# A change to a kernel

A Trainium2 kernel in Tile. Each change is traced through the code before it is run; then its result is given, and at the end why.

## The inputs

From the reference program:

~~~python
kernel_name = 'mk_sandwich_d2_jaxref_r8_0720e9'
~~~

The reference program's inputs, by name, type and shape:

~~~text
L0_attn_h: float32 [2, 512, 256]
L0_attn_wq: float32 [2048, 256]
L0_attn_bq: float32 [2048]
L0_attn_wk: float32 [2048, 256]
L0_attn_bk: float32 [2048]
L0_attn_wv: float32 [2048, 256]
L0_attn_bv: float32 [2048]
L0_attn_wo: float32 [256, 2048]
L0_attn_bo: float32 [256]
L0_attn_ln_g: float32 [256]
L0_attn_ln_b: float32 [256]
L0_ffn_gate_W_packed: int32 [2048, 128]
L0_ffn_gate_scales: float32 [2048, 8]
L0_ffn_up_W_packed: int32 [2048, 128]
L0_ffn_up_scales: float32 [2048, 8]
L0_ffn_down_W_packed: int32 [256, 1024]
L0_ffn_down_scales: float32 [256, 64]
L1_attn_W_qkv: float32 [768, 256]
L1_attn_W_out: float32 [256, 256]
L1_ffn_lut: float32 [16]
L1_ffn_gate_idx: int32 [688, 256]
L1_ffn_up_idx: int32 [688, 256]
L1_ffn_down_idx: int32 [256, 688]
~~~

## The kernel

This version passes the check below. Parts that the changes do not touch are left out, as marked.

~~~python
import math
from collections import deque
from contextlib import ExitStack
import concourse.bass as bass
import concourse.tile as tile
from concourse import mybir
from concourse._compat import with_exitstack
from concourse.masks import make_identity
F32 = mybir.dt.float32
I32 = mybir.dt.int32
F8 = mybir.dt.float8e4
U8 = mybir.dt.uint8
SIGN = 0x80808080 - (1 << 32)
REST3 = 0x1C1C1C1C
AF = mybir.ActivationFunctionType
ALU = mybir.AluOpType
P = 128
B = 2
S = 512
D = 256
NT = S // P
NK = D // P
NH = 16
HG = 2
NG = NH // HG
DK = 128
MLP = 2048
UNIT = 512
NU = MLP // UNIT
HT = 2
TU = HT * P
NUNIT = B * NT // HT
TURNED = [P, 4, NK, HT, 32]
INTER = 688
NO = -(-INTER // P)
EPS = 1e-5
EPS_LIN = 1e-9
NEG = -1e30
WARM = 9
REST = INTER - (NO - 1) * P
class Times:
    def __init__(self):
        self.seen = {}
        self.floor = {}
    @staticmethod
    def part(ap):
        size = ap.free_nbytes() // ap.free_size()
        lo = ap.offset % ap.ap[0][0]
        hi = lo + sum((n - 1) * step for step, n in tuple(ap.ap)[1:]) + 1
        return ap.name, lo * size, hi * size
    @staticmethod
    def on_chip(a):
        return hasattr(a, "rearrange") and hasattr(a, "space") and bass.MemoryType.DRAM not in str(a.space)
    def written(self, *aps):
        last = 0.0
        for ap in aps:
            name, lo, hi = self.part(ap)
            for a, b, end, write, _ in self.seen.get(name, ()):
                if write and a < hi and lo < b:
                    last = max(last, end)
        return last
    def start(self, who, outs, ins):
        at = 0.0
        for ap in (*outs, *ins):
            name, lo, hi = self.part(ap)
            at = max(at, self.floor.get(name, 0.0))
            for a, b, end, write, by in self.seen.get(name, ()):
                if by != who and a < hi and lo < b and (write or any(ap is o for o in outs)):
                    at = max(at, end + 0.12)
        return at
    def add(self, who, end, outs, ins):
        for aps, write in ((outs, True), (ins, False)):
            for ap in aps:
                name, lo, hi = self.part(ap)
                seen = self.seen.setdefault(name, [])
                seen.append((lo, hi, end, write, who))
                if len(seen) > 64:
                    del seen[:32]
    def end(self, name):
        return max((e for _, _, e, _, _ in self.seen.get(name, ())), default=0.0)
class Engine:
    def __init__(self, who, engine, times):
        self.who, self.engine, self.times = who, engine, times
        self.busy, self.fills, self.filling, self.table = 0.0, deque(), False, None
        self.spans = deque(maxlen=8)
        self.other = None
    def cost(self, name, n, more, psum):
        if self.who == "DVE":
            if n <= 4:
                return 0.15
            return {
                "tensor_scalar": 0.17 + n / (960 if psum else 1950),
                "copy_predicated": 0.19 + n / 960,
                "scalar_tensor_tensor": 0.2 + n / 940,
# ... lines 95 to 97 left out
                "transpose": 0.06 + n / 1000,
            }.get(name, 0.15 + n / 960)
        if self.who == "ACT":
            func = more.get("func")
            table = {AF.Exp: 1, AF.Gelu_apprx_tanh: 2, AF.Silu: 3}.get(func, self.table)
            load = 1.28 if table != self.table else 0.0
            self.table = table
            return load + 0.2 + n / 1000 + 0.1 * ("accum_out" in more)
        if n <= 4:
            return 0.57 if more.get("pow") else 0.25
        return 0.05 + n / 420
    def fill(self, until):
        self.filling = True
        while self.fills:
            us, reads, write = self.fills[0]
            if self.busy + us > until or (reads is not None and self.times.written(reads) > self.busy):
                break
            self.fills.popleft()
            write()
        self.filling = False
    def flush(self):
        self.filling = True
        while self.fills:
            self.fills.popleft()[2]()
        self.filling = False
    def __getattr__(self, name):
        write = getattr(self.engine, name)
        def written(*args, **more):
            out = args[0] if args else more["out"]
            outs = [a for a in (out, more.get("accum_out")) if Times.on_chip(a)]
            ins = [
                a
                for a in (*args[1:], *(a for k, a in more.items() if k not in ("out", "accum_out")))
                if Times.on_chip(a)
            ]
            start = self.times.start(self.who, outs, ins)
            if name == "dma_start":
                self.busy = max(self.busy, start) + (0.8 if len(outs) + len(ins) == 2 else 0.45)
                self.times.add("DMA", self.busy + 3.4, outs, ins)
                return write(*args, **more)
            if self.fills and not self.filling:
                self.fill(start - 0.1)
            start = max(start, self.busy)
            psum = any("PS" in str(a.space) for a in (*outs, *ins))
            if self.other and not psum and name in Engine.HELD:
                for a, b in self.other.spans:
                    if a <= start < b:
                        start = b
            kind = dict(more)
            if name == "activation":
                kind["func"] = args[2]
            if ALU.pow in args:
                kind["pow"] = True
            n = max(math.prod(a.shape[1:]) for a in (*outs, *ins))
            self.busy = start + self.cost(name, n, kind, psum)
            self.spans.append((start, self.busy))
            self.times.add(self.who, self.busy, outs, ins)
            return write(*args, **more)
        return written
    HELD = ("tensor_scalar", "tensor_tensor", "scalar_tensor_tensor", "copy_predicated", "tensor_mul", "tensor_add")
# ... lines 158 to 183 left out
):
    nc = tc.nc
    ctx.enter_context(tc.manual_schedule())
    const = ctx.enter_context(tc.tile_pool(name="const", bufs=1))
    acts = ctx.enter_context(tc.tile_pool(name="acts", bufs=4))
    small = ctx.enter_context(tc.tile_pool(name="small", bufs=6))
    fw = ctx.enter_context(tc.tile_pool(name="fw", bufs=1))
    w1 = ctx.enter_context(tc.tile_pool(name="w1", bufs=1))
    fh = ctx.enter_context(tc.tile_pool(name="fh", bufs=2))
    psum = ctx.enter_context(tc.tile_pool(name="psum", bufs=2, space=bass.MemoryType.PSUM))
    times = Times()
    vector, scalar = Engine("DVE", nc.vector, times), Engine("ACT", nc.scalar, times)
    pool, sync = Engine("POOL", nc.gpsimd, times), Engine("SP", nc.sync, times)
    vector.other = pool
    banks = {}
    def bank(tag):
        tile = psum.tile([P, 512], F32, tag=tag, name=f"ps_{tag}")
        used = banks.setdefault(tag, deque(maxlen=2))
        if len(used) == 2:
            times.floor[tile.name] = times.end(used[0])
        used.append(tile.name)
        return tile
    now = [0.0]
    chains = []
    behind = deque()
    def begin(chain, delay=0.0):
        chains.append([now[0] + delay, chain])
    def poll():
        while True:
            due = [c for c in chains if c[0] <= now[0]]
            if not due:
                return
            c = min(due, key=lambda c: c[0])
            wait = next(c[1], None)
            if wait is None:
                chains.remove(c)
            else:
                c[0] = now[0] + wait
    def catch_up():
        if behind:
            behind.popleft()()
    def finish_chains():
        while chains:
            now[0] = max(now[0], min(c[0] for c in chains))
            poll()
    def matmul(out, lhsT, rhs, start, stop, **more):
        nc.tensor.matmul(out, lhsT=lhsT, rhs=rhs, start=start, stop=stop, **more)
        now[0] = max(now[0], times.start("PE", [out], [lhsT, rhs]))
        now[0] += (math.prod(rhs.shape[1:]) / 0.6 + 5) / 1e3
        times.add("PE", now[0], [out], [lhsT, rhs])
    def transpose(out, in_):
        nc.tensor.transpose(out, in_, ident)
        now[0] = max(now[0], times.start("PE", [out], [in_])) + 0.11
        times.add("PE", now[0], [out], [in_])
    def until(*aps):
        return max(0.0, times.written(*aps) - now[0])
    x0 = [const.tile([P, NT, D], F32, name=f"x0_{b}") for b in range(B)]
    cols_sb = const.tile([P, 3 * NH + 2 * NK], F32, name="cols_sb")
    for t in range(NT):
        sync.dma_start(out=x0[0][:, t, :], in_=x[0][t * P : (t + 1) * P, :])
    sync.dma_start(out=cols_sb, in_=cols)
    cos_sb = const.tile([P, S], F32, name="cos_sb")
    sin_sb = const.tile([P, S], F32, name="sin_sb")
    bo_sb = const.tile([P, D], F32, name="bo_sb")
    lut_sb = const.tile([P, 16], F32, name="lut_sb")
    def col(kind, i):
        at = {"q": 0, "k": NH, "v": 2 * NH, "g": 3 * NH, "b": 3 * NH + NK}[kind] + i
        return cols_sb[:, at : at + 1]
    FULL = NO - 1
    wg = w1.tile([P, NK, FULL * P + 64 + REST], F32, name="wg")
    wu = w1.tile([P, NK, FULL * P], F32, name="wu")
    wd = w1.tile([P, NO, D], F32, name="wd")
    differ = const.tile([P, 8], I32, name="differ")
    mhalf = const.tile([P, NT], F32, name="mhalf")
    pool.memset(wu[:, 1, :P], 1.0)
    pool.memset(mhalf, -0.5)
    scalar.activation(small.tile([P, 1], F32, tag="ve", name="early"), mhalf[:, :1], AF.Identity)
    ident = const.tile([P, P], F32, name="ident")
    make_identity(nc, ident)
    mask = const.tile([P, S], F32, name="mask")
    def half(t, u):
        return t[:, HT * (u % 2) : HT * (u % 2) + HT, :]
    xs = [half(x0[u // 2], u) for u in range(NUNIT)]
    def chunk(t, kc):
        return t[:, :, kc].rearrange("p a j t -> p j a t")
    def stats(y, eps):
        st = small.tile([P, 6], F32, tag="st", name="st")
        mv = small.tile([P, 2], F32, tag="mv", name="mv")
        vector.bn_stats(st, y)
        vector.bn_aggr(mv, st)
        ve = small.tile([P, 1], F32, tag="ve", name="ve")
        pool.tensor_scalar(ve, mv[:, 1:2], eps, None, ALU.add)
        rstd = small.tile([P, 1], F32, tag="rstd", name="rstd")
        pool.tensor_tensor(rstd, ve, mhalf[:, :1], ALU.pow)
        shift = small.tile([P, 1], F32, tag="shift", name="shift")
        pool.tensor_scalar(shift, mv[:, 0:1], rstd, -1.0, ALU.mult, ALU.mult)
        return rstd, shift
    def add_scaled(x, y, rstd):
        vector.scalar_tensor_tensor(x, y, rstd, x, ALU.mult, ALU.add)
    def norms(u, y, stage, to, eps=EPS, strided=False):
        x = [xs[u][:, j, :] for j in range(HT)]
        first = [stats(t, eps) for t in y]
        second = []
        for j in range(HT):
            yield until(first[j][0])
            add_scaled(x[j], y[j], first[j][0])
            second.append(stats(x[j], EPS))
        n = acts.tile([P, HT, D], F32, tag="ln", name=f"ln{stage}_{u}")
        by_blocks = (u, stage) != (NUNIT - 1, 3)
        for j in range(HT):
            rstd, shift = second[j]
            yield until(rstd, shift)
            to_n, from_x = n[:, j, :], x[j]
            if not by_blocks:
                to_n = to_n.rearrange("p (k f c) -> p k f c", k=NK, c=4)
                from_x = from_x.rearrange(
                    "p (c f k) -> p k f c" if strided else "p (k c f) -> p k f c", k=NK, c=4
                )
            elif strided:
                to_n = to_n.rearrange("p (k m) -> p k m", k=NK)
                from_x = from_x.rearrange("p (m k) -> p k m", k=NK)
            scalar.activation(to_n, from_x, AF.Identity, bias=shift, scale=rstd)
        yield until(n)
        if by_blocks:
            tr = acts.tile([P, 4, NK, HT, 32], F32, tag="ln", name=f"tr{stage}_{u}")
            for j in range(HT):
                vector.transpose(
                    tr[:, :, :, j, :], n[:, j, :].rearrange("p (k c f) -> p c k f", k=NK, c=4)
                )
            for a in range(4):
                sync.dma_start(
                    out=to[:, a].rearrange("p k j t -> p (k j t)"),
                    in_=tr[32 * a : 32 * a + 32].rearrange("f c k j t -> f c (k j t)"),
                )
        else:
            pt = bank("t")
            for kc in range(NK):
                for j in range(HT):
                    transpose(
                        pt[:, kc * TU + j * P : kc * TU + (j + 1) * P],
                        n[:, j, kc * P : (kc + 1) * P],
                    )
            for kc in range(NK):
                scalar.copy(
                    to[:, :, kc].rearrange("p a j t -> p j a t"),
                    pt[:, kc * TU : (kc + 1) * TU].rearrange("p (j a t) -> p j a t", j=HT, a=4),
                )
        for j in range(HT):
            scalar.activation(x[j], x[j], AF.Identity, bias=first[j][1])
        yield until(to)
    terms = deque()
    def look_up_in(scratch, pieces):
        n = [to.shape[-1] for _, to in pieces]
        ix = [scratch[:, 3 + j % 2, : n[j]].bitcast(I32) for j in range(len(pieces))]
        def fetch(j):
            if j < len(pieces):
                sync.dma_start(out=ix[j], in_=pieces[j][0])
        fetch(0)
        def term(j, i):
            if i == 2:
                fetch(j + 1)
            to = pieces[j][1]
            e = to if i == 0 else scratch[:, i % 3, : n[j]]
            vector.tensor_scalar(
                e, ix[j], float(i), lut_sb[:, i : i + 1], ALU.is_equal, ALU.mult
            )
            if i:
                pool.tensor_add(to, to, e)
        terms.extend(lambda j=j, i=i: term(j, i) for j in range(len(pieces)) for i in range(16))
    def select_in(scratch, pieces):
        n = [to.shape[-1] for _, to in pieces]
        ix = [scratch[j % 2][:, : n[j]].bitcast(I32) for j in range(len(pieces))]
        words = lut_sb.bitcast(I32)
        def fetch(j):
            if j < len(pieces):
                sync.dma_start(out=ix[j], in_=pieces[j][0])
        def piece(j):
            to = pieces[j][1].bitcast(I32)
            m0, m1, m2, *s = (t[:, : n[j]].bitcast(I32) for t in scratch[2:])
            m3 = ix[j]
            def mask(m, bit):
                return lambda: vector.tensor_scalar(m, ix[j], 1 << bit, None, ALU.bitwise_and)
            def pair(t, i):
                return lambda: vector.tensor_scalar(
                    t,
                    m0,
                    differ[:, i : i + 1],
                    words[:, 2 * i : 2 * i + 1],
                    ALU.bitwise_and,
                    ALU.bitwise_xor,
                )
            def pick(t, m, other):
                return lambda: vector.copy_predicated(t, m, other)
            def first():
                fetch(j + 1)
                vector.tensor_scalar(
                    m0, ix[j], 31, 31, ALU.logical_shift_left, ALU.arith_shift_right
                )
            steps = [
                first, mask(m1, 1), pair(to, 0), pair(s[0], 1), pick(to, m1, s[0]),
                mask(m2, 2), pair(s[0], 2), pair(s[1], 3), pick(s[0], m1, s[1]), pick(to, m2, s[0]),
                mask(m3, 3), pair(s[0], 4), pair(s[1], 5), pick(s[0], m1, s[1]),
                pair(s[1], 6), pair(s[2], 7), pick(s[1], m1, s[2]), pick(s[0], m2, s[1]),
                pick(to, m3, s[0]),
# ... lines 388 to 390 left out
            return [
                (one if i in picks else two, None if i else ix[j], step) for i, step in enumerate(steps)
            ]
        fetch(0)
        for j in range(len(pieces)):
            vector.fills.extend(piece(j))
    def look_up(n):
        for _ in range(min(n, len(terms))):
            terms.popleft()()
    wg_u, wu_u, wd_u = [], [], []
    xT1 = [None] * NUNIT
    with ExitStack() as at:
        wp = at.enter_context(tc.tile_pool(name="wp", bufs=2))
        vp = at.enter_context(tc.tile_pool(name="vp", bufs=2))
        qk = at.enter_context(tc.tile_pool(name="qk", bufs=2))
        pr = at.enter_context(tc.tile_pool(name="pr", bufs=2))
        ac = at.enter_context(tc.tile_pool(name="ac", bufs=1))
        dq = at.enter_context(tc.tile_pool(name="dq", bufs=1))
        wts = {}
        def load(name, gg, part=None):
            if gg >= B * NG:
                return
            src = {"q": wq, "k": wk, "v": wv, "o": wo}[name]
            if not part:
                shape = {"o": [P, HG, D], "v": [P, NK, HG * DK]}.get(name, [P, HG, NK, DK])
                wts[name, gg] = wp.tile(shape, F32, tag=f"w{name}", name=f"w{name}_{gg}")
            if part is None:
                sync.dma_start(out=wts[name, gg], in_=src[gg % NG])
            else:
                sync.dma_start(out=wts[name, gg][:, part], in_=src[gg % NG][:, part])
        first, second = slice(0, TU), slice(TU, S)
        load("q", 0, 0)
        sync.dma_start(out=sin_sb[:, first], in_=sin[:, first])
        load("k", 0, 0)
        sync.dma_start(out=cos_sb[:, first], in_=cos[:, first])
        sync.dma_start(out=sin_sb[:, second], in_=sin[:, second])
        sync.dma_start(out=cos_sb[:, second], in_=cos[:, second])
        load("v", 0)
        load("q", 0, 1)
        load("k", 0, 1)
        load("v", 1)
        sync.dma_start(out=lut_sb, in_=lut.to_broadcast([P, 16]))
        load("q", 1)
        load("k", 1)
        load("o", 0)
        sync.dma_start(out=bo_sb, in_=bo.to_broadcast([P, D]))
        sync.dma_start(out=x0[1], in_=x[1].rearrange("(t p) d -> p t d", p=P))
        warm = bank("o")
        def warm_up(n):
            for _ in range(n):
                nc.tensor.matmul(warm[:, :P], lhsT=wu[:, 1, :P], rhs=wu[:, 1, :P], start=True, stop=True)
        warm_up(WARM)
        xTv = [ac.tile([P, NK, S], F32, name=f"xTv_{b}") for b in range(B)]
        xT0 = [
            ac.tile([P, NK, S] if b == 0 else [P, 4, NK, NT, 32], F32, name=f"xT0_{b}") for b in range(B)
        ]
        acc = ac.tile([P, NT, D], F32, name="h")
        turned = ac.tile([P, 4, 13, 32], F32, name="turned")
        pool.memset(mask, 0.0)
        vector.memset(turned, 0.0)
        holder = [None]
        def first_norms(b, wait):
            n = [
                acts.tile([P, HT, D], F32, tag="ln", name=f"n0_{b}_{j}") for j in range(NT // HT)
            ]
            st = small.tile([P, NT, 6], F32, tag="st0", name="st0", bufs=2)
            mv = small.tile([P, NT, 2], F32, tag="mv0", name="mv0", bufs=2)
            ve = small.tile([P, 2, NT], F32, tag="ve0", name="ve0", bufs=2)
            rstd = small.tile([P, 2, NT], F32, tag="rstd0", name="rstd0", bufs=2)
            shift = small.tile([P, 2, NT], F32, tag="shift0", name="shift0", bufs=2)
            def factors(k, ts, scale, more):
                vector.tensor_scalar(
                    ve[:, k, ts], mv[:, ts, 1], scale, more, ALU.mult, ALU.add
                )
                pool.tensor_tensor(rstd[:, k, ts], ve[:, k, ts], mhalf[:, ts], ALU.pow)
            def shifted(k, ts):
                vector.scalar_tensor_tensor(
                    shift[:, k, ts], mv[:, ts, 0], -1.0, rstd[:, k, ts], ALU.mult, ALU.mult
                )
            def norm(k, t, to):
                scalar.activation(
                    to,
                    x0[b][:, t, :],
                    AF.Identity,
                    bias=shift[:, k, t : t + 1],
                    scale=rstd[:, k, t : t + 1],
                )
            def finished(t):
                shifted(0, slice(t, t + 1))
                norm(0, t, n[t // HT][:, t % HT, :])
            def statistics(t):
                vector.bn_stats(st[:, t, :], x0[b][:, t, :])
            def variance(t):
                vector.bn_aggr(mv[:, t, :], st[:, t, :])
            def factor(t):
                factors(0, slice(t, t + 1), 1.0 + EPS, EPS * EPS)
            def spread(t):
                return (
                    n[t // HT][:, t % HT, :].rearrange("p (k f c) -> p k f c", k=NK, c=4),
                    x0[b][:, t, :].rearrange("p (k c f) -> p k f c", k=NK, c=4),
                )
            def centred(t):
                to, x = spread(t)
                vector.tensor_scalar(
                    to,
                    x,
                    mv[:, t, 0:1],
                    rstd[:, 0, t : t + 1],
                    ALU.subtract,
                    ALU.mult,
                )
            def turn(pt, kc, t):
                transpose(pt, n[t // HT][:, t % HT, kc * P : (kc + 1) * P])
            def affine(engine, to, pt, kc):
                if engine is scalar:
                    scalar.activation(to, pt, AF.Identity, bias=col("b", kc), scale=col("g", kc))
                else:
                    vector.tensor_scalar(to, pt, col("g", kc), col("b", kc), ALU.mult, ALU.add)
            if wait:
# ... lines 510 to 533 left out
                for kc in range(NK):
                    x = xT0[b][:, :, kc].rearrange("p a j t -> p a (j t)")
                    affine(scalar, x, x, kc)
                    yield wait
            else:
                minus = wu[:, 0, :P]
                scalar.mul(minus, ident, -1.0)
                def diagonal(t):
                    scalar.activation(
                        wu[:, 0, (t + 1) * P : (t + 2) * P],
                        minus,
                        AF.Identity,
                        scale=rstd[:, 0, t : t + 1],
                    )
# ... lines 548 to 553 left out
                for t in range(HT):
                    diagonal(t)
                quarters = [[bank(tag) for _ in range(NK)] for tag in "ts"]
                for t in range(HT):
                    for kc in range(NK):
                        matmul(
                            quarters[0][kc][:, t * P : (t + 1) * P],
                            n[0][:, t, kc * P : (kc + 1) * P],
                            wu[:, 0, (t + 1) * P : (t + 2) * P],
                            True,
                            True,
                        )
                centred(2)
# ... lines 567 to 580 left out
            for kc in range(NK):
                (scalar.copy if kc or wait else pool.tensor_copy)(
                    xTv[b][:, kc, :].rearrange("p (t a j) -> p t j a", t=NT, j=4),
                    xT0[b][:, kc, :].rearrange("p (t j a) -> p t j a", t=NT, j=4)
                    if b == 0
                    else xT0[b][:, :, kc].rearrange("p j t a -> p t j a"),
                )
            yield 30.0
            while holder[0] is not None:
                yield 4.0
            holder[0] = b
            every = slice(0, NT)
            factors(1, every, 1.0, EPS)
            yield 2.0
# ... lines 595 to 602 left out
        def dequantised(packed, scales, u, name, w):
            cs = slice(u * UNIT, (u + 1) * UNIT)
            pk = dq.tile([P, UNIT], I32, tag="pk", name=f"pk_{name}{u}")
            sync.dma_start(out=pk, in_=packed[:, cs])
            sc = dq.tile([P, UNIT], F32, tag="sc", name=f"sc_{name}{u}")
            if name == "d":
                sync.dma_start(
                    out=sc, in_=scales[:, cs].unsqueeze(1).to_broadcast([8, P // 8, UNIT])
                )
            else:
                for half in range(2):
                    sync.dma_start(
                        out=sc[64 * half : 64 * half + 64],
                        in_=scales[4 * half : 4 * half + 4, cs]
                        .unsqueeze(0)
                        .to_broadcast([P // 8, 4, UNIT]),
                    )
            p8 = dq.tile([P, UNIT], U8, tag="p8", name="p8")
            c8 = dq.tile([P, 2, UNIT], U8, tag="c8", name="c8")
            t8 = dq.tile([P, UNIT], U8, tag="t8", name="t8")
# ... lines 623 to 638 left out
            def values():
                vector.scalar_tensor_tensor(
                    w,
                    c8.bitcast(F8),
                    64.0,
                    sc.unsqueeze(1).to_broadcast([P, 2, UNIT]),
                    ALU.mult,
                    ALU.mult,
                )
            behind.extend([lambda: scalar.copy(p8, pk), bits, values])
        jobs = deque()
        for u in range(NU):
            for src, sc, name, to in ((gate_p, gate_s, "g", wg_u), (up_p, up_s, "u", wu_u)):
                w = fw.tile([P, 2, UNIT], F32, name=f"w{name}{u}")
                jobs.append((src, sc, u, name, w))
                to.append(w)
        for u in range(NU):
            w = fw.tile([P, 2, UNIT], F32, name=f"wd{u}")
            jobs.append((down_p, down_s, u, "d", w))
            wd_u.append(w)
        scratch = fh.tile([P, 5, wg.shape[-1]], F32, tag="hT", name="scratch", bufs=1)
        look_up_in(scratch, [(gate_i[:, kc, :], wg[:, kc, :]) for kc in range(NK)])
        words = lut_sb.bitcast(I32).rearrange("p (i j) -> p i j", j=2)
        p_at = [0, 128, 384, 768]
        scale = 1.0 / math.sqrt(DK)
        NS = B * NH
        qT, kT, vs, pT, ps_p, yb = {}, {}, {}, {}, {}, {}
        sums, rs = {}, {}
        def inverted(i):
            rs[i] = small.tile([P, NT], F32, tag="rs", name="rs")
            vector.reciprocal(rs[i], sums[i])
        def project(*args):
            for _ in projection(*args):
                pass
        def projection(kind, i, tag="mm"):
# ... lines 674 to 677 left out
            a = qk.tile([P, S], F32, tag="ra", name="ra")
            r = qk.tile([P, S], F32, tag="rr", name="rr")
            to = qk.tile([P, S], F32, tag=f"T{kind}", name=f"{kind}T")
            lo, hi = slice(0, 64), slice(64, 128)
            for cs in [slice(0, TU), slice(TU, S)] if i == 0 else [slice(0, S)]:
                ps = bank(tag)
                for kc in range(NK):
                    matmul(
                        ps[:, cs],
                        w[:, hh, kc, :],
                        chunk(xT0[b], kc) if b else xT0[b][:, kc, cs],
                        kc == 0,
                        kc == NK - 1,
                    )
                yield
                def by_scalar():
                    scalar.activation(a[:, cs], ps[:, cs], AF.Identity, bias=bias)
                    pool.tensor_mul(a[:, cs], a[:, cs], cos_sb[:, cs])
                first_half = i == 0 and cs.start == 0
                if i and (kind == "k") == (i > 1):
                    by_scalar()
                elif not first_half:
                    vector.scalar_tensor_tensor(
                        a[:, cs], ps[:, cs], bias, cos_sb[:, cs], ALU.add, ALU.mult
                    )
                vector.scalar_tensor_tensor(
                    r[lo, cs], ps[hi, cs], bias[hi], sin_sb[hi, cs], ALU.add, ALU.mult
                )
                vector.scalar_tensor_tensor(
                    r[hi, cs], ps[lo, cs], bias[lo], sin_sb[lo, cs], ALU.add, ALU.mult
                )
                if first_half:
                    by_scalar()
            if (kind, i) == ("k", 1):
                inverted(0)
            (pool if i > 1 or kind == "q" else vector).tensor_add(to, a, r)
            (qT if kind == "q" else kT)[i] = to
        def values(gg, pair, tag="mm"):
            b = gg // NG
            if pair == 0:
                vs[gg] = vp.tile([P, NT, HG * DK], F32, tag="v", name=f"v_{gg}")
            ps = bank(tag)
            for j in range(2):
                t = 2 * pair + j
                for kc in range(NK):
                    matmul(
                        ps[:, j * TU : (j + 1) * TU],
                        xTv[b][:, kc, t * P : (t + 1) * P],
                        wts["v", gg][:, kc, :],
                        kc == 0,
                        kc == NK - 1,
                    )
            scalar.copy(vs[gg][:, 2 * pair : 2 * pair + 2, :].rearrange("p t d -> p (t d)"), ps)
        def scores(i, it, ps):
            p, mn = ps_p[i]
            n = (it + 1) * P
            vector.tensor_tensor_reduce(
                out=p[:, p_at[it] : p_at[it] + n],
                in0=ps,
                in1=mask[:, S - n :],
                scale=-scale,
                scalar=3e38,
                op0=ALU.add,
                op1=ALU.min,
                accum_out=mn[:, it : it + 1],
            )
        def score_matmul(i, it, ps):
            n = (it + 1) * P
            matmul(ps, qT[i][:, it * P : n], kT[i][:, :n], True, True)
        def exps(i, it):
            p, mn = ps_p[i]
            pi = p[:, p_at[it] : p_at[it] + (it + 1) * P]
            scalar.activation(
                pi,
                pi,
                AF.Exp,
                bias=mn[:, it : it + 1],
                scale=-1.0,
                accum_out=sums[i][:, it : it + 1],
            )
        def turned_p(i):
            p, _ = ps_p.pop(i)
            for it in reversed(range(NT)):
                n = it + 1
                vector.transpose(
                    turned[:, :, 3 * it : 3 * it + n, :].rearrange("p j t b -> p t j b"),
                    p[:, p_at[it] : p_at[it] + n * P].rearrange("p (t j a) -> p t j a", t=n, j=4),
                )
            pT[i] = pr.tile([P, 4, 13, 32], F32, tag="pT", name="pT", bufs=1)
            for j in range(4):
                sync.dma_start(
                    out=pT[i][:, j].rearrange("p t b -> p (t b)"),
                    in_=turned[32 * j : 32 * j + 32].rearrange("a j t b -> a j (t b)"),
                )
        oT = {}
        def attended(i):
            gg, hh = divmod(i, HG)
            po = bank("t")
            for jt in range(NT):
                matmul(
                    po[:, jt * P :],
                    vs[gg][:, jt, hh * DK : (hh + 1) * DK],
                    pT[i][:, :, 4 * jt : 10 + jt : 3, :].rearrange("p i t b -> p t i b"),
                    jt == 0,
                    jt == NT - 1,
                )
            oT[i] = vp.tile([P, S], F32, tag="oT", name="oT")
            scalar.activation(oT[i], po, AF.Identity, bias=col("v", i % NH))
        def projected_out(i):
            b, h = divmod(i, NH)
            gg, hh = divmod(i, HG)
            if h == 0:
                yb[b] = [bank("o") for _ in range(NT // 2)]
            for t in range(NT):
                matmul(
# ... lines 793 to 796 left out
                    h == NH - 1,
                    skip_group_check=True,
                )
        def attention_sums(b):
            for t2 in range(NT // 2):
                h = acc[:, 2 * t2 : 2 * t2 + 2, :].rearrange("p t d -> p (t d)")
                vector.tensor_add(h, h, yb[b][t2])
        def after_attention(b):
            yield 0.5
            for u in (2 * b, 2 * b + 1):
                xT1[u] = late.get("lw", acts).tile(
                    TURNED, F32, tag="xT1", name=f"xT1_{u}", bufs=2
                )
                y = [half(acc, u)[:, j, :] for j in range(HT)]
                yield from norms(u, y, 1, xT1[u], strided=True)
            holder[0] = None
        hT1 = {}
        def ffn_hidden(u):
            if u % 2 == 0:
                hT1[u] = fh.tile([P, MLP // P, TU], F32, tag="hT", name=f"hT_{u}", bufs=1)
            else:
                hT1[u] = late["lw"].tile([P, MLP // P, TU], F32, tag="hTb", name=f"hT_{u}")
            nc_u = UNIT // P
            for c2 in range(0, MLP // P, 2):
                pg, pu = bank("mm"), bank("s")
                for ps, ws in ((pg, wg_u), (pu, wu_u)):
                    if ps is pu:
                        yield
                    for j in range(2):
                        q, r = divmod(c2 + j, nc_u)
                        for kc in range(NK):
                            matmul(
                                ps[:, j * TU : (j + 1) * TU],
                                ws[q][:, kc, r * P : (r + 1) * P],
                                chunk(xT1[u], kc),
# ... lines 832 to 834 left out
                ge = fh.tile([P, 2 * TU], F32, tag="ge", name="ge")
# ... lines 836 to 840 left out
        def ffn_out(u):
            po = bank("o")
            for t in range(HT):
                for c in range(MLP // P):
# ... lines 845 to 856 left out
        def after_ffn(u, po):
            xT2[u] = late["lp"].tile(TURNED, F32, tag="xT2", name=f"xT2_{u}", bufs=1)
            yield from norms(u, [po[:, j * D : (j + 1) * D] for j in range(HT)], 2, xT2[u])
            yield from linear_attention(u)
        xT2, late = {}, {}
        def slot(i):
# ... lines 863 to 879 left out
            if i == NH + 1:
                flat = [
                    [t.rearrange("p k c -> p (k c)") for t in (up_i, wu)],
                    [t[0].rearrange("p k s -> p (k s)") for t in (xT0, xTv)],
                ]
                parts = [[t[:, at : at + TU] for at in range(0, t.shape[-1], TU)] for t in flat[1]]
                select_in(
                    parts[0] + parts[1],
                    [tuple(t[:, at : at + TU] for t in flat[0]) for at in range(0, NK * FULL * P, TU)],
                )
            now_in, done = i < NS, not (jobs or behind)
            if now_in:
                ps_p[i] = (
                    pr.tile([P, 1280], F32, tag="p", name="p"),
                    small.tile([P, NT], F32, tag="mn", name="mn"),
                )
                sums[i] = small.tile([P, NT], F32, tag="sm", name="sm")
                s3 = bank("s")
                score_matmul(i, 3, s3)
                scores(i, 3, s3)
                s2 = bank("s")
                score_matmul(i, 2, s2[:, :384])
                score_matmul(i, 0, s2[:, 384:])
                scores(i, 2, s2[:, :384])
                exps(i, 3)
                scores(i, 0, s2[:, 384:])
                s1 = bank("t")
                score_matmul(i, 1, s1[:, :256])
                scores(i, 1, s1[:, :256])
# ... lines 909 to 912 left out
            if i < NS - 2:
                look_up(i > 0)
            else:
                assert not terms
            for kind in "qk":
# ... lines 918 to 928 left out
            if now_in:
                p, _ = ps_p[i]
                for it in reversed(range(NT)):
                    pi = p[:, p_at[it] : p_at[it] + (it + 1) * P]
                    scalar.mul(pi, pi, rs[i][:, it : it + 1])
            if 2 <= i < NS + 2:
                projected_out(i - 2)
# ... lines 936 to 938 left out
                values(1, 1, "t")
            if i in (1, 2):
                ahead = projection("q", i + 2)
                next(ahead)
            if 1 <= i < NS + 1:
                attended(i - 1)
            if i == 0:
                values(1, 0)
            if now_in:
                turned_p(i)
            if i in (1, 2):
                next(ahead, None)
            poll()
            if i < NS - HG:
                if i > 1:
                    values(i // 2 + 1, odd)
            elif i <= NS:
                next(main)
                next(main)
            poll()
            if i < NS - 2:
                look_up(done)
            catch_up()
        pair = projection("q", 0), projection("k", 0, "o")
        next(pair[0])
        begin(first, next(first))
        pool.affine_select(
            out=mask,
            in_=mask,
            compare_op=ALU.is_ge,
            fill=NEG,
            base=S - P,
            pattern=[[-1, S]],
            channel_multiplier=1,
        )
        next(pair[1])
        for step in (*pair, *pair):
            next(step, None)
        values(0, 0, "t")
        project("q", 1, "o")
        begin(first_norms(1, 1.0), 45.0)
        main = ffn_hidden(0)
        for i in range(NS + 2):
            slot(i)
        attention_sums(1)
        begin(after_attention(1))
    lw = late["lw"] = ctx.enter_context(tc.tile_pool(name="lw", bufs=1))
    lp = late["lp"] = ctx.enter_context(tc.tile_pool(name="lp", bufs=2))
    gp = ctx.enter_context(tc.tile_pool(name="gp", bufs=2))
    ones = lw.tile([P, TU], F32, name="ones")
    pool.memset(ones, 1.0)
    wqkv_sb = lw.tile([P, NK, 3 * D], F32, name="wqkv_sb")
    sync.dma_start(out=wqkv_sb, in_=wqkv)
    wout_sb = lw.tile([P, NK, D], F32, name="wout_sb")
    sync.dma_start(out=wout_sb, in_=wout)
    carry = {}
    scratch = lw.tile([P, 8, 2 * D], F32, name="scratch2")
    vector.flush()
    select_in(
        [scratch[:, j] for j in range(8)],
        [
            tuple(t[:, o : o + 2, :].rearrange("p o d -> p (o d)") for t in (down_i, wd))
            for o in range(0, NO, 2)
        ],
    )
    def linear_attention(u):
        def flat(t):
            return t.rearrange("p k t -> p (k t)")
        def project(part, tag):
            ps = bank(tag)
            for ch in range(NK):
                for kc in range(NK):
                    matmul(
                        ps[:, ch * TU : (ch + 1) * TU],
                        wqkv_sb[:, kc, part * D + ch * P : part * D + (ch + 1) * P],
                        chunk(xT2[u], kc),
                        kc == 0,
                        kc == NK - 1,
                    )
            return ps
        def of(name, bufs=1):
            return lp.tile([P, NK, TU], F32, tag=name, name=f"{name}_{u}", bufs=bufs)
        k, q, v, ek, eq = of("k"), of("q"), of("v"), of("ek"), of("eq")
        last = u == NUNIT - 1
        for part, e, f in ((1, ek, k), (0, eq, q)):
            ps = project(part, "mm")
            scalar.activation(flat(e), ps, AF.Relu, scale=-1.0)
            scalar.activation(flat(f), ps, AF.Relu)
            if last:
                scalar.activation(e, e, AF.Exp, scale=-1.0)
                vector.tensor_scalar(e, e, -1.0, 1.0, ALU.add, ALU.add)
                pool.tensor_add(f, f, e)
            else:
                yield until(f)
        ps = project(2, "s")
        scalar.copy(flat(v), ps)
        if not last:
            for e in (ek, eq):
# ... lines 1037 to 1043 left out
        def running_sum(to, of_):
            for ch in range(NK):
                before = carry[to is kvs, u - 1][:, ch, TU - 1 :] if u % 2 else 0.0
                vector.tensor_tensor_scan(
                    to[:, ch, :], ones, of_[:, ch, :], before, ALU.mult, ALU.add
                )
            carry[to is kvs, u] = to
# ... lines 1051 to 1060 left out
        for ch in range(NK):
            for t in range(HT):
                part = ch, slice(t * P, (t + 1) * P)
                vector.reciprocal(den[:, *part], den[:, *part])
                pool.tensor_mul(lT[:, *part], v[:, *part], den[:, *part])
                yield 0.3
        yield until(lT)
        po = bank("t" if last else "o")
        for t in range(HT):
            for ch in range(NK):
# ... lines 1071 to 1078 left out
        t = gp.tile(TURNED, F32, tag="xT3", name=f"xT3_{u}", bufs=4)
# ... lines 1080 to 1082 left out
    hT2 = [lw.tile([P, NO, TU], F32, name=f"hT2_{j}") for j in range(2)]
    for t in hT2:
        pool.memset(t[:, FULL, :], 0.0)
    def silu_hidden(u):
        hT = hT2[u % 2]
        def product(ps, at, w, cols):
            for kc in range(NK):
                matmul(
                    ps[: cols.stop - cols.start, at : at + TU],
                    w[:, kc, cols],
                    chunk(xT3[u], kc),
                    kc == 0,
                    kc == NK - 1,
                )
        for o in range(0, NO, 2):
            pg, pu = bank("mm"), bank("s")
            for j in range(2):
                at = j * TU
                if o + j < FULL:
                    product(pg, at, wg, slice((o + j) * P, (o + j + 1) * P))
                    yield
                    product(pu, at, wu, slice((o + j) * P, (o + j + 1) * P))
                    if j == 0:
                        yield
                else:
                    product(pg, at, wg, slice(FULL * P, FULL * P + 64 + REST))
            si = gp.tile([P, 2 * TU], F32, tag="si", name="si")
            if o + 1 < FULL:
                scalar.activation(si, pg, AF.Silu)
                vector.tensor_mul(hT[:, o : o + 2, :].rearrange("p c t -> p (c t)"), si, pu)
            else:
                scalar.activation(si[:, :TU], pg[:, :TU], AF.Silu)
                vector.tensor_mul(hT[:, o, :], si[:, :TU], pu[:, :TU])
# ... lines 1116 to 1120 left out
    def silu_out(u):
        for t in range(HT):
            po = bank("o")[:, :D]
            last = (u, t) == (NUNIT - 1, HT - 1)
            for cs in [slice(0, P), slice(P, D)] if last else [slice(0, D)]:
                for o in range(NO):
                    matmul(
                        po[:, cs],
                        hT2[u % 2][:, o, t * P : (t + 1) * P],
                        wd[:, o, cs],
                        o == 0,
                        o == NO - 1,
                    )
                    if o % 2 and (o + 1 < NO or cs.stop < D):
                        yield
            begin(written(u, t, po))
            yield
    def written(u, j, y):
        x = xs[u][:, j, :]
        row = ((u % 2) * HT + j) * P
        to = out[u // 2][row : row + P]
# ... lines 1142 to 1148 left out
        st = small.tile([P, 2, 6], F32, tag="st", name="st_last")
        mv = small.tile([P, 2], F32, tag="mv", name="mv_last")
# ... lines 1151 to 1153 left out
        ve = small.tile([P, 1], F32, tag="ve", name="ve_last")
        vector.tensor_scalar(ve, mv[:, 1:2], EPS, None, ALU.add)
        rstd = small.tile([P, 1], F32, tag="rstd", name="rstd_last")
        pool.tensor_tensor(rstd, ve, mhalf[:, :1], ALU.pow)
        centred = acts.tile([P, HT, D], F32, tag="ln", name="centred")[:, 0, :]
# ... lines 1159 to 1161 left out
    def run(work, steps=99):
        for _, _ in zip(range(steps), work):
            poll()
# ... lines 1165 to 1173 left out
    for u in range(NUNIT):
        while u not in xT3:
            now[0] = max(now[0], min(c[0] for c in chains))
            poll()
        run(hidden or silu_hidden(u))
        hidden = silu_hidden(u + 1) if u + 1 in xT3 else None
        if hidden:
            run(hidden, 4)
        run(silu_out(u))
    finish_chains()
def _layout(i):
# ... lines 1185 to 1187 left out
    def by_group(w):
        return w.reshape(NG, HG * DK, NK, 4, 32).transpose(0, 4, 3, 2, 1).reshape(NG, P, NK, HG * DK)
    def by_head_chunk(w):
        return w.reshape(NG, HG, DK, NK, 4, 32).transpose(0, 5, 4, 1, 3, 2).reshape(NG, P, HG, NK, DK)
    def by_head(v):
        return v.reshape(-1, P).T
    def by_parity(w):
        return w.reshape(MLP // 256, P, 2, -1).transpose(3, 0, 2, 1).reshape(-1, MLP)
    def contracted(w):
        return w.reshape(w.shape[0], -1, P).transpose(2, 1, 0)
    def turned(w):
        return w.reshape(4, 32, -1).transpose(1, 0, 2).reshape(w.shape)
    def by_half(s):
        return s.reshape(4, 2, -1).transpose(1, 0, 2).reshape(s.shape)
    theta = (1.0 / 10000.0 ** (np.arange(0, DK, 2, dtype=np.float32) / np.float32(DK))).astype(np.float32)
    freqs = np.arange(S, dtype=np.float32)[None, :] * theta[:, None]
# ... lines 1204 to 1238 left out
def kernel(**inputs):
    import concourse.bacc as bacc
    from concourse.bass_utils import run_bass_kernel_spmd
    nc = bacc.Bacc("TRN2", target_bir_lowering=False, num_devices=1)
    arrays, args = {}, {}
    for name, a in _layout(inputs).items():
        arrays[f"in_{name}"] = a
        args[name] = nc.dram_tensor(
            f"in_{name}", a.shape, mybir.dt.from_np(a.dtype), kind="ExternalInput"
        ).ap()
    args["out"] = nc.dram_tensor("out_0", (B, S, D), F32, kind="ExternalOutput").ap()
# ... lines 1250 to 1254 left out
~~~

## The check

Each version is built for the chip and then run in the instruction-level simulator with its race detector on. The run must end, and the outputs must be finite and agree with the reference within bounds. A version can fail by a data race, a semaphore race, a deadlock, NaN or inf, wrong values, a read of memory that it has not written, or a refusal by the build. The simulator fills memory that was never written with NaN and refuses most reads of bytes that still belong to an earlier tile. Tile gives a tile its slot at its first write; tiles of one tag take their slots in the order in which the code first writes them, while other ready work may be reordered; a deadlock over slots is found when the kernel is built.

## Change 1, to the kernel above

~~~diff
--- before.py
+++ after.py
@@ -15,6 +15,7 @@
 AF = mybir.ActivationFunctionType
 ALU = mybir.AluOpType
 P = 128
+HALF = P // 2
 B = 2
 S = 512
 D = 256
@@ -226,10 +227,15 @@
         while chains:
             now[0] = max(now[0], min(c[0] for c in chains))
             poll()
+    halved = [False]
     def matmul(out, lhsT, rhs, start, stop, **more):
-        nc.tensor.matmul(out, lhsT=lhsT, rhs=rhs, start=start, stop=stop, **more)
+        m = lhsT.shape[-1]
+        step = HALF if halved[0] else P
+        for at in range(0, m, step):
+            part = slice(at, min(at + step, m))
+            nc.tensor.matmul(out[part], lhsT=lhsT[:, part], rhs=rhs, start=start, stop=stop, **more)
         now[0] = max(now[0], times.start("PE", [out], [lhsT, rhs]))
-        now[0] += (math.prod(rhs.shape[1:]) / 0.6 + 5) / 1e3
+        now[0] += (math.prod(rhs.shape[1:]) / (1.2 if m == HALF else 0.6) + 5) / 1e3
         times.add("PE", now[0], [out], [lhsT, rhs])
     def transpose(out, in_):
         nc.tensor.transpose(out, in_, ident)
@@ -316,6 +322,7 @@
                     in_=tr[32 * a : 32 * a + 32].rearrange("f c k j t -> f c (k j t)"),
                 )
         else:
+            halved[0] = False
             pt = bank("t")
             for kc in range(NK):
                 for j in range(HT):
@@ -741,9 +748,15 @@
                 op1=ALU.min,
                 accum_out=mn[:, it : it + 1],
             )
+        zeros = mask[:, : HALF // 2].bitcast(mybir.dt.bfloat16)
         def score_matmul(i, it, ps):
-            n = (it + 1) * P
-            matmul(ps, qT[i][:, it * P : n], kT[i][:, :n], True, True)
+            for q0 in (0, HALF):
+                n = it * P + q0 + HALF
+                matmul(ps[q0 : q0 + HALF, :n], qT[i][:, n - HALF : n], kT[i][:, :n], True, True)
+                if q0 == 0:
+                    nc.tensor.matmul(
+                        ps[:HALF, n : n + HALF], lhsT=zeros, rhs=zeros, start=True, stop=True
+                    )
         def exps(i, it):
             p, mn = ps_p[i]
             pi = p[:, p_at[it] : p_at[it] + (it + 1) * P]
@@ -971,6 +984,7 @@
             pattern=[[-1, S]],
             channel_multiplier=1,
         )
+        halved[0] = True
         next(pair[1])
         for step in (*pair, *pair):
             next(step, None)
~~~

### Trace

1. The diff, in order.
 - `HALF = P // 2` is 64.
 - `matmul` gains a flag `halved`. While it is set, each call is issued as parts of 64 stationary columns, `out[part]` against `lhsT[:, part]`. This touches every PSUM tag: mm, s, t and o.
 - The modelled time per call becomes `1.2 if m == HALF else 0.6`.
 - `halved[0] = False` is set in the non-block branch of `norms`, before `bank("t")`.
 - `score_matmul` becomes two 64-row products plus a bf16 zero product, with both operands read from `mask`.
 - `halved[0] = True` is set after the `affine_select` on `mask`.

2. The loop in `matmul`. With m = 128 and the flag clear, `range(0, 128, 128)` gives one part, 0:128, which is the old instruction. With the flag set, the parts are 0:64 and 64:128. With m = 64 there is one part, 0:64; `score_matmul` then already passes a 64-row view as `out`. The tail product in `silu_hidden` has `cols` = 64 + REST, REST = 688 - 640 = 48, so m = 112. The parts are 0:64 and 64:112, and `out` is `ps[:112, ...]`, so neither slice leaves its operand.

3. Is every `lhsT` two-dimensional, so that `shape[-1]` is the column count? The printed callers pass `w[:, hh, kc, :]`, `n[0][:, t, ...]`, `xTv[b][:, kc, t * P : ...]`, `qT[i][:, n - HALF : n]`, `vs[gg][:, jt, ...]`, `ws[q][:, kc, ...]`, `wqkv_sb[:, kc, ...]`, `wg[:, kc, cols]`, `wu[:, kc, cols]` and `hT2[u % 2][:, o, ...]`. All are [128, M]. The four-dimensional `chunk(...)` views appear only as `rhs`. Calls in the unprinted lines of `projected_out`, `ffn_out`, `linear_attention` and `first_norms` cannot be read, and nothing is assumed of them.

4. Are the output placements legal? The output starts at partition 0 or 64. The Trainium skill's TensorE page makes the output's start partition the column tile, with legal starts at 0, 32, 64 and 96. Sixty-four columns at 64 fit. So do 48 at 64, which round up to quadrants 2 and 3. The contraction is always over 128 partitions from 0, so there is one row tile and the warning about different row tiles sharing a bank is not met.

5. Do the halves spoil accumulation? Take `values`, j = 0: kc=0 rows 0:64 start, kc=0 rows 64:128 start, kc=1 rows 0:64, kc=1 rows 64:128. The second start falls while the first half's group is open in the same bank. The skill's PSUM page says a first matmul clears the bits of the bank only in the quadrants it writes, and that groups in different quadrants of one bank are independent. Rows 0:64 are quadrants 0 and 1, and rows 64:128 are quadrants 2 and 3, so nothing is cleared across halves. The j = 1 start clears bits of finished j = 0 columns, not data, as before the change. `attended` behaves alike: jt=0 covers 512 columns, then jt=1..3 add narrower ranges in both halves. In `projected_out` the start flag is in an unprinted line. Whatever it is, each half gets the same flag sequence that the full product had, so each quadrant sees the same clears and additions.

6. Can the flag flip inside an open group? `next(pair[0])` runs before True, and its generator yields only after the whole kc loop, so that group is closed. The flip to False is in a chain reached through `poll()`, while `silu_out` yields at odd `o` in the middle of a group. A group can thus open as two halves with o = 0, 1 and continue as one 128-row product. At that moment the bits of its columns are set in all four quadrants by the halves, so the full product without start adds everywhere. The values are the same. A printed line showing a builder check against such a continuation does not exist.

7. `score_matmul`, it = 0: q0 = 0 gives n = 64, rows 0:64, queries 0:64, keys 0:64. The zero product fills `ps[:64, 64:128]`. Then q0 = 64 gives n = 128, rows 64:128, queries 64:128, keys 0:128. For it = 2: n = 320, zeros at 320:384, then n = 384. For it = 3: n = 448, zeros at 448:512, then n = 512. Every element of [128, (it+1)·128] that `scores` reads is written. For it = 0, `ps` is `s2[:, 384:]`, 128 columns wide, and for it = 1 it is `s1[:, :256]`, so the bounds hold.

8. Does replacing those scores by 0 change the result? `scores` adds `mask[:, S - n :]`. The mask keeps 0 where 384 + p - s >= 0. With s = 512 - n + k this is it·128 + p >= k. For p < 64 and k >= it·128 + 64 the test fails, so the mask is -1e30 throughout the zero block. Then (0 - 1e30)·(-scale) is large and positive, never wins the minimum, and the exponential gives 0. The diagonal key stays unmasked, so no row is empty.

9. Is `zeros` really zero, and written first? `mask[:, : HALF // 2]` is 32 fp32 columns, which become 64 bf16 columns when bitcast. For s < 32, 384 + p - s > 0, so the memset value 0.0 survives `affine_select`. Both writes are coded before `slot(0)`, and Tile derives the read-after-write dependence from the tile, since the view belongs to `mask`. Both operands are bf16, M = 64, N = 64 and the output is fp32 PSUM, which is legal for TensorE. The width-changing bitcast has a contiguous last dimension. The start of this product clears bits in quadrants 0 and 1 of a bank holding only one-shot products, and data remain.

10. Is anything unordered? The zero product bypasses `times`, but that object only steers emission order. Semaphores come from Tile's tracking of the real instruction. `scores` reads the PSUM slice and hence depends on all three products, which complete in program order on TensorE. Different column tiles may use one bank at once. The s2 pattern (it=2, it=0, then both reads) keeps its order.

11. Does the new time model upset the generators? A score of width N was modelled at N/0.6 + 5. Now it is (N - 64)/1.2 + N/1.2 + 10, a shift of some 50 ns downward. Other calls have m = 128 or 112 and are unchanged. Chains may be stepped at slightly different points, but `holder`, `finish_chains` and `vector.flush()` do not depend on exact times, and `terms` is drained by slot index. Unprinted lines of `slot` stay unread.

12. Weighing. No printed line leads to a failure. The riskiest new access is the PSUM block `ps[:HALF, n : n + HALF]`, which without its own write would be stale. The zero product and the -1e30 mask of step 8 close it. Second is the interleaved start of two halves in one bank, closed by the per-quadrant clear. What remains is a builder refusal over the bitcast or the 48-column tile, or a refusal of the group that changes width. The forecast is that the version passes.

Verdict before the run: it passes the check (chance of passing: 80 in 100).

### Result

The version passed the check.

## Why change 1 passed

A near version read memory that it had not written, or went out of bounds:

~~~text
RuntimeError: Attempt to read data for psum tensor ps_s_307 (id: 16) accessed memory that's potentially conflicting with
  - ps_s_151 (line 200, id: 2)
~~~

From that version to this one:

~~~diff
--- before.py
+++ after.py
@@ -38,4 +38,5 @@
 EPS_LIN = 1e-9
 NEG = -1e30
+WARM = 9
 REST = INTER - (NO - 1) * P
 class Times:
@@ -442,16 +443,9 @@
         sync.dma_start(out=bo_sb, in_=bo.to_broadcast([P, D]))
         sync.dma_start(out=x0[1], in_=x[1].rearrange("(t p) d -> p t d", p=P))
-        for tag, part in (("o", 4 * P), ("s", P + HALF), ("s", P + HALF), ("t", P), ("t", P)):
-            warm = bank(tag)
-            end = {"t": 2 * P}.get(tag, S)
-            for at in range(end - part, end, P):
-                cs = slice(at, min(at + P, end))
-                nc.tensor.matmul(
-                    warm[:, cs],
-                    lhsT=wu[:, 1, :P],
-                    rhs=wu[:, 1, : cs.stop - cs.start],
-                    start=True,
-                    stop=True,
-                )
+        warm = bank("o")
+        def warm_up(n):
+            for _ in range(n):
+                nc.tensor.matmul(warm[:, :P], lhsT=wu[:, 1, :P], rhs=wu[:, 1, :P], start=True, stop=True)
+        warm_up(WARM)
         xTv = [ac.tile([P, NK, S], F32, name=f"xTv_{b}") for b in range(B)]
         xT0 = [
@@ -755,8 +749,13 @@
                 accum_out=mn[:, it : it + 1],
             )
+        zeros = mask[:, : HALF // 2].bitcast(mybir.dt.bfloat16)
         def score_matmul(i, it, ps):
             for q0 in (0, HALF):
                 n = it * P + q0 + HALF
                 matmul(ps[q0 : q0 + HALF, :n], qT[i][:, n - HALF : n], kT[i][:, :n], True, True)
+                if q0 == 0:
+                    nc.tensor.matmul(
+                        ps[:HALF, n : n + HALF], lhsT=zeros, rhs=zeros, start=True, stop=True
+                    )
         def exps(i, it):
             p, mn = ps_p[i]
~~~

The easiest place to break is the block `ps[:HALF, n : n + HALF]`. With queries split in halves, the first half multiplies only `kT[i][:, :n]`, so rows 0:64 of the last 64 columns get no score, yet `scores` reads the whole `in0=ps`. The line that keeps it right is the extra `nc.tensor.matmul(ps[:HALF, n : n + HALF], lhsT=zeros, rhs=zeros, start=True, stop=True)`: each score tile writes that block itself. Its zeros are then exact to mask, since for p < 64 and k >= it·128 + 64 the mask holds `NEG`.

The near version lacks this product. It wrote parts of the banks once by warm-up, for `s` the columns 320:512 and for `t` 128:256, which cover the blocks at 320:384, 448:512 and 192:256. A new `bank("s")` is a new tile, however, and does not inherit those bytes. The message says reading `ps_s_307` touched memory potentially conflicting with `ps_s_151`; the reader is likely the `tensor_tensor_reduce` in `scores`. The deciding rule is the check's: the simulator refuses most reads of bytes still belonging to an earlier tile.

The half-width products themselves are sound by the skill's PSUM page: clearing goes by bank and quadrant, and rows 0:64 and 64:128 share no quadrant.

On a chip. No chip run of this version is shown, and a pass in the simulator leaves that open.

The trace in hindsight. The forecast was right. Steps 7 and 8 decided it: 7 shows every element read by `scores` is written in its own tile, 8 that the zeros are masked. Step 12 named the same block as the riskiest access. The pass settles step 12's open doubts: the bf16 bitcast, the 48-column part and the change of width did not cause a refusal. Steps 3, 5 and 11 left calls in `projected_out`, `ffn_out`, `linear_attention`, `first_norms` or `slot` unread. Whether the flag flips inside an open group, as step 6 allows, no printed run shows.

To carry over. When a product is narrowed to skip masked scores but the reader keeps its full width, check that each newly allocated PSUM tile has its skipped block written; an earlier fill of the bank through another tile does not count.
